# A change to a kernel

A Trainium2 kernel in raw Bass. Each change is traced through the code before it is run; then its result is given, and at the end why.

## The inputs

From the reference program:

~~~python
kernel_name = 'mk_vit_tower_postln_d2_tok_img1024_r4_90ddb8'
~~~

The reference program's inputs, by name, type and shape:

~~~text
x: float32 [64, 3, 128, 128]
L0_tok_Wp: float32 [256, 768]
L0_tok_b: float32 [256]
L0_attn_wq: float32 [256, 256]
L0_attn_wk: float32 [256, 256]
L0_attn_wv: float32 [256, 256]
L0_attn_wo: float32 [256, 256]
L0_ffn_w1: float32 [1024, 256]
L0_ffn_b1: float32 [1024]
L0_ffn_w2: float32 [256, 1024]
L0_ffn_b2: float32 [256]
L1_attn_Wq: float32 [16, 256, 64]
L1_attn_Wk: float32 [16, 256, 64]
L1_attn_Wv: float32 [16, 256, 64]
L1_attn_proj_w: float32 [256, 1024]
L1_attn_proj_b: float32 [256]
L1_ffn_Wg: float32 [8, 256]
L1_ffn_W1: float32 [8, 1024, 256]
L1_ffn_b1: float32 [8, 1024]
L1_ffn_Wo: float32 [256, 512]
L1_ffn_bo: float32 [256]
~~~

## The kernel

This version passes the check below. Parts that the changes do not touch are left out, as marked.

~~~python
from contextlib import ExitStack
import numpy as np
import concourse.bass as bass
from concourse import mybir
F32 = mybir.dt.float32
BF16 = mybir.dt.bfloat16
U32 = mybir.dt.uint32
ALU = mybir.AluOpType
ACT = mybir.ActivationFunctionType
AX = mybir.AxisListType
P = 128
IMAGES, TOK, DIM = 64, 64, 256
# ... lines 13 to 16 left out
DC = DIM // P
# ... lines 18 to 24 left out
EXPERTS, FF = 8, 512
# ... lines 26 to 31 left out
def wait(eng, sem, value):
    if not isinstance(value, int) or value > 0:
        eng.wait_ge(sem, value)
# ... lines 35 to 53 left out
def build(nc, A, out, upto=9):
    ctx = ExitStack()
    with ctx:
# ... lines 57 to 71 left out
        with ExitStack() as mlp:
# ... lines 73 to 76 left out
            embed_and_rotary_attention(nc, A, S)
            if upto >= 2:
                quantised_mlp(nc, A, S)
        if upto >= 3:
            S["h_rows"] = nc.dram_tensor("h_rows", (TOKENS, DIM), F32, kind="Internal").ap()
            S.update(wg=sb("wg", [P, DC * EXPERTS]), logit=sb("logit", [P, TILES, EXPERTS]))
            cross_head_attention(nc, A, S)
        if upto >= 4:
            experts(nc, A, S, out)
        else:
            store_h(nc, S, out)
def store_h(nc, S, out):
    stored = S["sem"]("stored")
    with nc.Block() as block:
        @block.sync
        def _(sp):
            sp.dma_start(out.rearrange("(t p) d -> p t d", p=P), S["h"][:, :, :]).then_inc(stored, 16)
            sp.wait_ge(stored, 16)
def embed_and_rotary_attention(nc, A, S):
# ... lines 96 to 101 left out
    with ExitStack() as c:
# ... lines 103 to 133 left out
        top = sb("top", [P, HEADS0])
# ... lines 135 to 154 left out
        w_hi, w_lo, setup_dve, setup_pool = sem("w_hi"), sem("w_lo"), sem("setup_dve"), sem("setup_pool")
# ... lines 156 to 180 left out
        with nc.Block() as block:
            @block.sync
            def _(sp):
                sp.dma_start(whole["wp"][:, :], A["wp"]).then_inc(weights_in, 16)
                sp.dma_start(patches[:, 0:FIRST, :], A["patches"][:, 0:FIRST, :]).then_inc(first_in, 16)
                for name in ("wqkv", "wo"):
                    sp.dma_start(whole[name][:, :], A[name]).then_inc(weights_in, 16)
                sp.wait_ge(weights_in, 48)
                sp.wait_ge(consts_in, 16 * CONSTANTS)
                for part in range(4):
                    if part >= 2:
                        sp.wait_ge(x_split, 2 * (part - 1) * PT)
                    place = part % 2 * PT
                    skip = FIRST if part == 0 else 0
                    sp.dma_start(patches[:, place + skip:place + PT, :],
                                 A["patches"][:, part * PT + skip:(part + 1) * PT, :]
                                 ).then_inc(patches_in[part], 16)
                    if part == 0:
                        for dst, name in ((w1f, "w1"), (w2f, "w2"), (S["b1"], "b1"), (S["b2"], "b2")):
                            sp.dma_start(dst[:, :], A[name]).then_inc(mlp_in, 16)
            @block.scalar
            def _(act):
                for dst, name in ((ident, "ident"), (posb, "pos"), (tokb, "tok_b"), (rope_c, "rope_c"),
                                  (rope_s, "rope_s"), (mask_f, "mask0")):
                    act.dma_start(dst[:, :], A[name]).then_inc(consts_in, 16)
                act.wait_ge(weights_in, 48)
                for name in ("wp", "wqkv", "wo"):
                    nc.scalar.copy(parts[name][0][:, :], whole[name][:, :]).then_inc(w_hi, 1)
                act.wait_ge(consts_in, 16 * CONSTANTS)
                nc.scalar.copy(mask[:, :], mask_f[:, :])
                nc.scalar.copy(ident_bf[:, :], ident[:, :]).then_inc(w_hi, 1)
# ... lines 212 to 249 left out
            def _(pool):
# ... lines 251 to 265 left out
                def split(t, part):
# ... lines 267 to 270 left out
                    nc.gpsimd.tensor_tensor(x_lo[:, :], src, x_hi[:, :],
                                            ALU.subtract).then_inc(x_split, 1)
# ... lines 273 to 305 left out
            def _(dve):
                dve.wait_ge(weights_in, 48)
                for n, name in enumerate(("wp", "wqkv", "wo")):
                    dve.wait_ge(w_hi, n + 1)
                    nc.vector.tensor_tensor(parts[name][1][:, :], whole[name][:, :], parts[name][0][:, :],
                                            ALU.subtract).then_inc(w_lo, 1)
                dve.wait_ge(consts_in, 16 * CONSTANTS)
                nc.vector.tensor_tensor(posb[:, :], posb[:, :], tokb[:, :], ALU.add).then_inc(setup_dve, 1)
                def largest(n):
                    nc.vector.tensor_reduce(wmax[:, n:n + 1], (w1f, w2f)[n][:, :], AX.X, ALU.max,
# ... lines 316 to 323 left out
                def quantise(n):
# ... lines 325 to 328 left out
                    nc.vector.tensor_scalar(q[:, :, :].rearrange("p a b -> p (a b)"), w[:, :], ROUND, None,
                                            ALU.subtract).then_inc(setup_dve, 1)
# ... lines 331 to 335 left out
                def normalise(t):
                    wait(dve, rstd_ready, 2 * t + 2)
                    nc.vector.tensor_scalar(h[:, t, :], h[:, t, :], mv[:, 0:1], rstd[:, 0:1],
                                            ALU.subtract, ALU.mult).then_inc(ln_ready, 1)
                    wait(dve, ln_ready, t + 1)
                    nc.vector.tensor_reduce(amax[:, bass.ds(t, 1)] if not isinstance(t, int) else amax[:, t:t + 1],
                                            h[:, t, :], AX.X, ALU.max,
                                            apply_absolute_value=True)
                def body(t, par, _):
                    if on(t - 2, N):
                        wait(dve, aT_hi_ready, t - 1)
                        wait(dve, wo_done, t - 2)
                        nc.vector.tensor_tensor(aT_lo[:, :], ps_t[:, 0:DIM], aT_hi[:, :],
                                                ALU.subtract).then_inc(aT_lo_ready, 1)
                    if on(t, N):
                        wait(dve, hT_hi_ready, t + 1)
                        wait(dve, v_done, t)
                        nc.vector.tensor_tensor(hT_lo[:, :], tr[:, :], hT_hi[:, :],
                                                ALU.subtract).then_inc(hT_lo_ready, 1)
                    if on(t - 1, N):
                        s4 = ps_s.rearrange("p bank half (a b) -> p (bank half) a b", b=TOK)
                        t3 = top[:, :].rearrange("p (j a) -> p j a", j=4)
                        wait(dve, scores_done, t)
                        nc.vector.tensor_reduce(t3, s4, AX.X, ALU.max).then_inc(shift_ready, 1)
                        wait(dve, shift_ready, 2 * t - 1)
                        wait(dve, probs_ready, t - 1)
                        nc.vector.tensor_tensor(shifted[:, :].rearrange("p (j a b) -> p j a b", j=4, b=TOK), s4,
                                                t3.unsqueeze(3).to_broadcast([P, 4, 4, TOK]),
                                                ALU.subtract).then_inc(shift_ready, 1)
# ... lines 365 to 426 left out
            def _(pe):
# ... lines 428 to 503 left out
                pe.wait_ge(w_lo, 1)
                embed(0)
                pe.wait_ge(consts_in, 16 * CONSTANTS)
                pe.wait_ge(w_hi, 4)
                pe.wait_ge(w_lo, 3)
# ... lines 509 to 512 left out
def quantised_mlp(nc, A, S):
# ... lines 514 to 519 left out
    with ExitStack() as c:
# ... lines 521 to 540 left out
        def quantise(eng, unit, n):
# ... lines 542 to 546 left out
            unit.tensor_scalar(xq[:, :], rounding[:, :], ROUND, None, ALU.subtract).then_inc(s["xq_ready"], 1)
        with nc.Block() as block:
# ... lines 549 to 576 left out
            def _(dve):
                def scales(col, data, w, mx, all_, done):
                    nc.vector.tensor_reduce(col[:, 0:1], data, AX.X, ALU.max).then_inc(s[mx], 1)
# ... lines 580 to 594 left out
                def largest(n):
                    for f in range(0, HC, 2):
                        wait(dve, s["gelu_ready"], HC * n + f + 2)
                        col = n * 4 + f // 2
                        nc.vector.tensor_reduce(hmax[:, bass.ds(col, 1)], hidden[:, f:f + 2, bass.ts(n, W)],
                                                AX.XY, ALU.max, apply_absolute_value=True).then_inc(s["hmax_ready"], 1)
# ... lines 601 to 627 left out
                def normalise(t):
                    wait(dve, s["mlp_rstd"], 2 * t + 2)
                    nc.vector.tensor_scalar(h[:, t, :], h[:, t, :], mv[:, 0:1], rstd[:, 0:1],
                                            ALU.subtract, ALU.mult).then_inc(s["mlp_norm"], 1)
# ... lines 632 to 697 left out
def cross_head_attention(nc, A, S):
# ... lines 699 to 706 left out
    QKV = 3 * HEADS1 * DK1
    OC = HEADS1 * DK1 // P
    with ExitStack() as c:
# ... lines 710 to 714 left out
        w_hi, w_lo = sb("wqkv1_hi", [P, DC * QKV], BF16), sb("wqkv1_lo", [P, DC * QKV], BF16)
        wp_hi, wp_lo = sb("wp1_hi", [P, OC * DIM], BF16), sb("wp1_lo", [P, OC * DIM], BF16)
        stage = qkv[1][:, :, :, :, :].rearrange("p x g i t -> p (x g i t)")
        stage_w = stage[:, 0:DC * QKV].rearrange("p (kk n) -> p kk n", kk=DC)
        stage_p = stage[:, DC * QKV:DC * QKV + OC * DIM]
        def weights(n, w, p):
            if n == 3:
                return p
            w = w.rearrange("p (kk n) -> p kk n", kk=DC) if len(w.shape) == 2 else w
            return w[:, :, n * QKV // 3:(n + 1) * QKV // 3]
        mask = sb("mask1", [P, 512], BF16)
        mask_f = sb("mask1_f", [P, 512])
        bp = sb("bp", [P, DIM])
        hs = sb("hs", [P, 2, DIM])
        hT_hi = [sb(f"h1T_hi{u}", [P, DC, MACRO], BF16) for u in range(2)]
        hT_lo = [sb(f"h1T_lo{u}", [P, DC, MACRO], BF16) for u in range(2)]
        top = sb("top1", [P, 8])
        sums = sb("sums1", [P, 8])
        inv = sb("inv1", [P, 8])
        shifted = sb("shifted1", [P, 512])
        probs = sb("probs1", [P, 512])
        normed = sb("normed1", [P, 512])
        probsT = sb("probsT1", [P, 512])
        vdiag = sb("vdiag", [P, 8, P])
        oT_hi, oT_lo = sb("oT_hi", [P, OC, P], BF16), sb("oT_lo", [P, OC, P], BF16)
        g_rows, g_rowsT = sb("g_rows", [P, DIM]), sb("g_rowsT", [P, DIM])
        ps_tr = ps("ps_tr1", [P, DC, MACRO])
        ps_p = [ps(f"ps_p{u}", [P, 2, MACRO]) for u in range(2)]
        ps_s = ps("ps_s1", [P, 512])
        ps_t = ps("ps_t1", [P, 512])
        ps_v = ps("ps_v1", [P, 512])
        ps_o = ps("ps_o1", [P, 512])
        ps_y = ps("ps_y1", [P, 512])
# ... lines 748 to 754 stand in the diff
        def rows(m):
            return h[:, 2 * m:2 * m + 2, :] if isinstance(m, int) else h[:, bass.ts(m, 2), :]
        def sequence(eng, body):
            body(0, 0)
            body(1, 1)
            with eng.Fori(1, M // 2 - 1) as pair:
                body(2 * pair, 0)
                body(2 * pair + 1, 1)
            for m in range(M - 2, M + 2):
                body(m, m % 2)
        with nc.Block() as block:
            @block.sync
            def _(sp):
                for n in range(4):
                    if n == 1:
                        sp.dma_start(S["wg"][:, :], A["wg"]).then_inc(s["a1_consts"], 16)
                        sp.dma_start(bp[:, :], A["bp"]).then_inc(s["a1_consts"], 16)
                        sp.dma_start(mask_f[:, :], A["mask1"]).then_inc(s["a1_consts"], 16)
                    sp.dma_start(weights(n, stage_w, stage_p),
                                 weights(n, A["wqkv1"], A["wp1"])).then_inc(w_in[n], 16)
                with sp.Fori(0, TILES) as j:
                    sp.wait_ge(s["a1_norm"], j + 1)
                    sp.dma_start(S["h_rows"][bass.ts(j, P), :], h[:, j, :]).then_inc(s["h_out"], 16)
                sp.wait_ge(s["h_out"], 16 * TILES)
            def slot_index(m, u):
                return 4 * (m - 1) + u
# ... lines 781 to 785 left out
            def _(act):
                def high(n):
                    act.wait_ge(w_in[n], 16)
                    nc.scalar.copy(weights(n, w_hi[:, :], wp_hi[:, :]),
                                   weights(n, stage_w, stage_p)).then_inc(s["a1_w_hi"], 1)
                def transposed(m, par):
                    wait(act, s["a1_tr_done"], m + 1)
                    wait(act, s["proj_done"], R * (m - 1))
                    nc.scalar.copy(hT_hi[par][:, :, :], ps_tr[:, :, :]).then_inc(s["a1_hT_hi"], 1)
                def evacuate(m, par, r):
                    wait(act, s["proj_done"], R * m + r + 1)
                    if r == 0:
                        wait(act, s["a1_vT_done"], 4 * (m - 1))
                        if isinstance(m, int) and m == 1:
                            act.wait_ge(s["a1_w_lo"], 4)
                    i = 4 * (r % 4)
                    nc.scalar.copy(qkv[par][0:64, r // 4, :, i:i + 3:2, :].rearrange("p g a t -> p a g t"),
                                   ps_p[r % 2][0:64, :, :].rearrange("p a (g t) -> p a g t", t=4)
                                   ).then_inc(s["proj_act"], 1)
                def body(m, par):
                    for u in range(4):
                        k = slot_index(m, u)
                        if u % 2 and on(gate_index(m, u - 1), TILES):
                            wait(act, s["g_trans"], gate_index(m, u - 1) + 1)
                            nc.scalar.copy(g_rowsT[:, :], ps_y[:, DIM:2 * DIM]).then_inc(s["g_hT"], 1)
                        if on(m, M):
                            evacuate(m, par, 3 * u)
# ... lines 813 to 819 stand in the diff
                        if on(k - 1, UNITS):
                            wait(act, s["a1_pT_done"], k)
                            wait(act, s["a1_pv"], k - 1)
                            nc.scalar.copy(probsT[:, :], ps_t[:, :]).then_inc(s["a1_pT"], 1)
                        if on(m, M):
                            evacuate(m, par, 3 * u + 1)
                        if on(k - 1, UNITS):
                            wait(act, s["a1_pv"], k)
                            if (u - 1) % 2 == 0:
                                wait(act, s["a1_out"], 2 * m - 3 + (u + 1) // 2)
                            src = ps_o[:, :].rearrange("p (ca m two t) -> p two m ca t", ca=8, two=2, t=4)
                            half = slice(64 * ((u - 1) % 2), 64 * ((u - 1) % 2) + 64)
                            dst = oT_hi[:, :, half].rearrange("p m (ca pp t) -> p pp m ca t", pp=2, t=4)
                            for pp in range(2):
                                for ip in range(2):
                                    ins = nc.scalar.copy(dst[64 * ip:64 * ip + 64, pp], src[64 * pp:64 * pp + 64, ip])
                            ins.then_inc(s["oT_hi_ready"], 1)
                        if on(k, UNITS):
                            wait(act, s["a1_vT_done"], k + 1)
                            wait(act, s["a1_pv"], k)
                            nc.scalar.copy(vdiag[0:64, :, 0:64],
                                           ps_v[0:64, :].rearrange("p (a d) -> p a d", d=64)
                                           ).then_inc(s["vdiag_act"], 1)
                        if on(m, M):
                            evacuate(m, par, 3 * u + 2)
                        if u == 1 and on(m + 1, M):
# ... lines 846 to 888 left out
            def _(dve):
                def low(n):
                    dve.wait_ge(s["a1_w_hi"], n + 1)
                    nc.vector.tensor_tensor(weights(n, w_lo[:, :], wp_lo[:, :]),
                                            weights(n, stage_w, stage_p),
                                            weights(n, w_hi[:, :], wp_hi[:, :]),
                                            ALU.subtract).then_inc(s["a1_w_lo"], 1)
                def transposed(m, par):
                    wait(dve, s["a1_hT_hi"], m + 1)
                    wait(dve, s["proj_done"], R * (m - 1))
                    nc.vector.tensor_tensor(hT_lo[par][:, :, :], ps_tr[:, :, :], hT_hi[par][:, :, :],
                                            ALU.subtract).then_inc(s["a1_hT_lo"], 1)
                def evacuate(m, par, r):
                    wait(dve, s["proj_done"], R * m + r + 1)
                    if r == 0:
                        wait(dve, s["a1_vT_done"], 4 * (m - 1))
                    i = 4 * (r % 4) + 1
                    nc.vector.tensor_copy(qkv[par][0:64, r // 4, :, i:i + 3:2, :].rearrange("p g a t -> p a g t"),
                                          ps_p[r % 2][64:128, :, :].rearrange("p a (g t) -> p a g t", t=4)
                                          ).then_inc(s["proj_dve"], 1)
                def gate(j):
                    wait(dve, s["g_logit"], j + 1)
                    nc.vector.tensor_copy(S["logit"][:, bass.ds(j, 1), :].rearrange("p a e -> p (a e)"),
                                          ps_y[:, DIM:DIM + EXPERTS])
                def body(m, par):
                    for u in range(4):
                        k = slot_index(m, u)
# ... lines 916 to 923 stand in the diff
                                                    ALU.subtract).then_inc(s["a1_shift"], 1)
                        if on(m, M):
                            evacuate(m, par, 3 * u)
                            if isinstance(m, int) and m == 0 and u < 3:
                                low(u + 1)
                        if u % 2 and on(tile_index(m, u), TILES):
                            j = tile_index(m, u)
                            wait(dve, s["a1_out"], j + 1)
                            nc.vector.tensor_tensor(h[:, j, :], ps_y[:, 0:DIM], h[:, j, :],
                                                    ALU.add).then_inc(s["a1_res"], 1)
                            if on(j - 1, TILES):
                                gate(j - 1)
                            wait_apart(dve, s["a1_res"], j + 1)
                            nc.vector.bn_stats(bn[:, :], h[:, j, :]).then_inc(s["a1_var"], 1)
                            wait_apart(dve, s["a1_var"], 2 * j + 1)
                            nc.vector.bn_aggr(mv[:, :], bn[:, :]).then_inc(s["a1_var"], 1)
                        elif u % 2 and on(gate_index(m, u - 1), TILES):
                            gate(gate_index(m, u - 1))
                        if on(k, UNITS):
                            wait(dve, s["a1_probs"], k + 1)
                            nc.vector.tensor_reduce(sums[:, :], probs[:, :].rearrange("p (a b) -> p a b", b=64),
                                                    AX.X, ALU.add).then_inc(s["a1_sum"], 1)
                            wait(dve, s["a1_sum"], k + 1)
                            wait(dve, s["a1_normed"], k)
                            nc.vector.reciprocal(inv[:, :], sums[:, :]).then_inc(s["a1_inv"], 1)
                        if on(m, M):
                            evacuate(m, par, 3 * u + 1)
                        if on(k - 1, UNITS):
# ... lines 952 to 958 left out
                            for pp in range(2):
                                for ip in range(2):
                                    q = slice(64 * ip, 64 * ip + 64)
                                    ins = nc.vector.tensor_tensor(lo[q, pp], src[64 * pp:64 * pp + 64, ip],
                                                                  hi[q, pp], ALU.subtract)
# ... lines 964 to 974 left out
                        if u % 2 and on(tile_index(m, u), TILES):
                            j = tile_index(m, u)
                            wait(dve, s["a1_rstd"], 2 * j + 2)
                            nc.vector.tensor_scalar(h[:, j, :], h[:, j, :], mv[:, 0:1], rstd[:, 0:1],
                                                    ALU.subtract, ALU.mult).then_inc(s["a1_norm"], 1)
# ... lines 980 to 984 left out
            def _(pe):
                def transposes(m):
                    wait(pe, s["hs_ready"], m + 1)
                    wait(pe, s["a1_hT_lo"], m)
                    for j in range(2):
                        for kk in range(DC):
                            ins = nc.tensor.transpose(ps_tr[:, kk, j * P:(j + 1) * P],
                                                      hs[:, j, kk * P:(kk + 1) * P], ident[:, :])
                    ins.then_inc(s["a1_tr_done"], 1)
                def project(m, par, r):
                    if r == 0:
                        wait(pe, s["a1_hT_hi"], m + 1)
                        wait(pe, s["a1_hT_lo"], m + 1)
                    if isinstance(m, int) and m == 0 and r % 4 == 0:
                        pe.wait_ge(s["a1_w_lo"], r // 4 + 1)
                    wait(pe, s["proj_act"], R * m + r - 1)
                    wait(pe, s["proj_dve"], R * m + r - 1)
                    x = [(hT_hi[par][:, kk, :], hT_lo[par][:, kk, :]) for kk in range(DC)]
                    for a in range(2):
                        col = (2 * r + a) * P
                        w = [(w_hi[:, kk * QKV + col:kk * QKV + col + P], w_lo[:, kk * QKV + col:kk * QKV + col + P])
                             for kk in range(DC)]
                        ins = split_matmul(nc, ps_p[r % 2][:, a, :], w, x)
                    ins.then_inc(s["proj_done"], 1)
                def body(m, par):
                    prev = qkv[1 - par]
                    for u in range(4):
                        k = slot_index(m, u)
                        if on(k, UNITS):
                            if isinstance(m, int) and m == 1 and u == 0:
                                pe.wait_ge(s["mask_ready"], 1)
                                pe.wait_ge(s["a1_w_lo"], 4)
# ... lines 1017 to 1023 stand in the diff
                                cc, ab, pp = g // 4, g // 2 % 2, g % 2
                                q, kx = (prev[0:64, x, UG * u + g, :, :].rearrange("p i t -> p (i t)") for x in (0, 1))
                                ins = nc.tensor.matmul(ps_s[64 * ab:64 * ab + 64, (2 * cc + pp) * 64:(2 * cc + pp + 1) * 64],
                                                       q, kx, start=False, stop=g >= UG - 4, skip_group_check=True)
                            ins.then_inc(s["a1_scores"], 1)
                        if on(m, M):
                            project(m, par, 3 * u)
                        if u % 2 and on(gate_index(m, u - 1), TILES):
                            wait(pe, s["g_hT"], gate_index(m, u - 1) + 1)
                            for kk in range(DC):
                                ins = nc.tensor.matmul(ps_y[:, DIM:DIM + EXPERTS], g_rowsT[:, kk * P:(kk + 1) * P],
                                                       S["wg"][:, kk * EXPERTS:(kk + 1) * EXPERTS],
                                                       start=kk == 0, stop=kk == DC - 1)
                            ins.then_inc(s["g_logit"], 1)
                        if u % 2 and on(tile_index(m, u), TILES):
                            j = tile_index(m, u)
                            wait(pe, s["oT_hi_ready"], 2 * j + 2)
                            wait(pe, s["oT_lo_ready"], 2 * j + 2)
                            wait(pe, s["a1_res"], j)
                            split_matmul(nc, ps_y[:, 0:DIM],
                                         [(oT_hi[:, n, :], oT_lo[:, n, :]) for n in range(OC)],
                                         [(wp_hi[:, n * DIM:(n + 1) * DIM], wp_lo[:, n * DIM:(n + 1) * DIM])
                                          for n in range(OC)]).then_inc(s["a1_out"], 1)
                        if on(k - 1, UNITS):
                            wait(pe, s["a1_normed"], k)
                            wait(pe, s["a1_pT"], k - 1)
# ... lines 1050 to 1066 left out
                        if on(k, UNITS):
                            wait(pe, s["vdiag_act"], k)
                            if u == 0:
                                wait(pe, s["proj_act"], R * m)
                                wait(pe, s["proj_dve"], R * m)
                            wait_apart(pe, s["vdiag_dve"], k)
                            for ca in range(8):
                                g = UG * u + 2 * ca
                                ins = nc.tensor.transpose(ps_v[:, ca * 64:(ca + 1) * 64],
                                                          prev[0:64, 2, g:g + 2, :, :].rearrange("p g i t -> p (g i t)"),
                                                          ident[0:64, 0:64])
                            ins.then_inc(s["a1_vT_done"], 1)
                        if on(m, M):
                            project(m, par, 3 * u + 2)
                        if u == 1 and on(m + 1, M):
                            transposes(m + 1)
                        if u % 2 == 0 and on(gate_index(m, u), TILES):
                            wait(pe, s["g_rows"], gate_index(m, u) + 1)
                            for kk in range(DC):
                                ins = nc.tensor.transpose(ps_y[:, DIM + kk * P:DIM + (kk + 1) * P],
                                                          g_rows[:, kk * P:(kk + 1) * P], ident[:, :])
                            ins.then_inc(s["g_trans"], 1)
                transposes(0)
                sequence(pe, body)
def experts(nc, A, S, out):
    h, ident, ident_bf = S["h"], S["ident"], S["ident_bf"]
    bn, mv, rstd, neg_half = S["bn"], S["mv"], S["rstd"], S["neg_half"]
    N = TILES
    E = EXPERTS
    SLOT_TILES = 2 * TOKENS // P + E
# ... lines 1097 to 1102 stand in the diff
    bias_rows = nc.dram_tensor("bias_rows", (3, E * 2 * FF), BF16, kind="Internal").ap()
    with ExitStack() as c:
        def sb(name, shape, dt=F32, cc=c):
            return S["sb"](name, shape, dt, cc)
        w_hi, w_lo = sb("we_hi", [P, E, WCOLS], BF16), sb("we_lo", [P, E, WCOLS], BF16)
        wo_hi, wo_lo = sb("wo2_hi", [P, FC * DIM], BF16), sb("wo2_lo", [P, FC * DIM], BF16)
        bias3 = sb("bias3", [3, E * 2 * FF], BF16)
        ones3 = sb("ones3", [3, P], BF16)
        bo = sb("bo", [P, DIM])
        share = [sb(f"share{n}", [P, N]) for n in range(2)]
        owner = sb("owner", [P, SLOT_TILES], mybir.dt.int32)
# ... lines 1114 to 1120 stand in the diff
                return S["sb"](name, shape, dt, cg)
            stage = gb("stage_we", [P, RING, WCOLS])
            wo_f = gb("wo_f", [P, FC * DIM])
            b1f = gb("b1f", [P, 64])
            b1r = gb("b1r", [P, 64])
            b1p = gb("b1p", [P, 3, 64], BF16)
            lower_f = gb("lower_f", [P, P])
            lower = gb("lower", [P, P], BF16)
            ones = gb("ones", [P, P], BF16)
            count = gb("count", [P, P])
            row = gb("row", [P, 1])
            rank = gb("rank", [P, E])
            tnum = gb("tnum", [P, 2, N])
            big = {n: gb("g_" + n, [P, N, E]) for n in
                   ("p", "d", "pm", "oh0", "oh1", "cum_a", "cum_b", "cnt", "pos", "sel")}
            assigned = gb("assigned", [P, N, E], BF16)
            col = {n: gb("gc_" + n, [P, N]) for n in ("mx", "se", "cm", "v0", "v1", "slotf0", "slotf1", "hi0", "hi1",
                                                 "lo0", "lo1")}
            exp8 = {n: gb("ge_" + n, [P, E]) for n in ("t", "end_a", "end_b", "off")}
            belongs = gb("belongs", [P, SLOT_TILES, E])
            ownf = gb("ownf", [P, SLOT_TILES])
            spare = gb("spare", [P, SLOT_TILES])
            lo1 = [gb(f"lo1{n}", [P, N, P], BF16) for n in range(2)]
            hi1 = [gb(f"hi1{n}", [P, N, 2 * SLOT_TILES], BF16) for n in range(2)]
            ps_pre = S["ps"]("ps_gpre", [P, N * E], F32, cg)
            ps_cnt = S["ps"]("ps_gcnt", [P, N * E], F32, cg)
            ps_inv = S["ps"]("ps_ginv", [P, 2 * SLOT_TILES], F32, cg)
            s = s_gate
            with nc.Block() as block:
                @block.sync
                def _(sp):
                    for dst, name in ((lower_f, "lower"), (b1f, "be"), (count, "count"), (row, "row"),
                                      (rank, "rank"), (tnum, "tnum"), (bo, "bo")):
                        src = A[name].rearrange("p (c n) -> p c n", c=2) if name == "tnum" else A[name]
                        sp.dma_start(dst[:], src).then_inc(s["e_consts"], 16)
# ... lines 1156 to 1164 stand in the diff
                    sp.wait_ge(s["e_bias_dma"], 16)
                    sp.dma_start(bias3[:, :], bias_rows).then_inc(s["e_bias_dma"], 16)
                    sp.wait_ge(s["e_bias_dma"], 32)
                @block.scalar
# ... lines 1169 to 1175 stand in the diff
                    high(0)
                    act.wait_ge(s["e_consts"], 16 * 8)
                    nc.scalar.copy(lower[:, :], lower_f[:, :])
                    nc.scalar.copy(wo_hi[:, :], wo_f[:, :]).then_inc(s["e_wo_hi"], 1)
                    for e in range(1, E):
                        high(e)
                    K = SLOT_TILES
                    for ch in range(2):
                        act.wait_ge(s["g_hi"], ch + 1)
                        act.wait_ge(s["g_hi_high"], ch + 1)
                        nc.scalar.activation(hi1[ch][:, :, K:2 * K], hi1[ch][:, :, K:2 * K], ACT.Copy,
                                             scale=row[:, 0:1]).then_inc(s["g_hi_rest"], 1)
                @block.gpsimd
# ... lines 1189 to 1195 stand in the diff
                    K = SLOT_TILES
                    for ch in range(2):
                        pool.wait_ge(s["g_hi"], ch + 1)
                        nc.gpsimd.tensor_tensor(hi1[ch][:, :, 0:K], hi1[ch][:, :, K:2 * K],
                                                tnum[:, ch, :].unsqueeze(2).to_broadcast([P, N, K]),
                                                ALU.mult).then_inc(s["g_hi_high"], 1)
                @block.tensor
                def _(pe):
                    pe.wait_ge(s["g_pool"], 1)
                    pe.wait_ge(s["e_wo_hi"], 1)
                    pe.wait_ge(s["g_count"], 1)
                    a = assigned[:, :, :].rearrange("p t e -> p (t e)")
                    nc.tensor.matmul(ps_pre[:, :], lower[:, :], a, start=True, stop=True)
                    nc.tensor.matmul(ps_cnt[:, :], ones[:, :], a, start=True, stop=True).then_inc(s["g_count"], 1)
                    for ch in range(2):
                        pe.wait_ge(s["g_lo1"], ch + 1)
                        pe.wait_ge(s["g_hi_rest"], ch + 1)
                        for t in range(N):
                            ins = nc.tensor.matmul(ps_inv[:, :], lo1[ch][:, t, :], hi1[ch][:, t, :],
                                                   start=ch == 0 and t == 0, stop=ch == 1 and t == N - 1)
                        ins.then_inc(s["g_inv"], 1)
                @block.vector
                def _(dve):
                    chain = [0]
                    def link(ins):
                        chain[0] += 1
                        ins.then_inc(s["g_chain"], 1)
                        dve.wait_ge(s["g_chain"], chain[0])
                    def over_e(x):
                        return x[:, :].unsqueeze(2).to_broadcast([P, N, E])
                    def over_t(x):
                        return x[:, :].unsqueeze(1).to_broadcast([P, N, E])
# ... lines 1228 to 1231 left out
                    link(nc.vector.tensor_reduce(col["mx"][:, :], S["logit"][:, :, :], AX.X, ALU.max))
                    tt(full("d"), S["logit"][:, :, :], over_e(col["mx"]), ALU.subtract)
                    dve.wait_ge(s["g_exp"], 1)
                    link(nc.vector.tensor_reduce(col["se"][:, :], full("p"), AX.X, ALU.add))
                    link(nc.vector.reciprocal(col["se"][:, :], col["se"][:, :]))
                    tt(full("p"), full("p"), over_e(col["se"]), ALU.mult)
                    dve.wait_ge(s["e_consts"], 16 * 8)
                    for ch in range(2):
                        pm, oh, v = full("p") if ch == 0 else full("pm"), full(f"oh{ch}"), col[f"v{ch}"]
                        link(nc.vector.tensor_reduce(v[:, :], pm, AX.X, ALU.max))
                        tt(full("sel"), pm, over_e(v), ALU.is_equal)
                        tt(full("sel"), full("sel"), over_t(rank), ALU.mult)
                        link(nc.vector.tensor_reduce(col["cm"][:, :], full("sel"), AX.X, ALU.max))
# ... lines 1245 to 1252 left out
                    nc.vector.tensor_tensor(assigned[:, :, :], full("oh0"), full("oh1"), ALU.add
                                            ).then_inc(s["g_count"], 1)
                    dve.wait_ge(s["e_consts"], 16 * 8)
                    small = 0
                    for part in range(3):
                        src = b1f if part == 0 else b1r
                        nc.vector.tensor_copy(b1p[:, part, :], src[:, :]).then_inc(s["e_small"], 1)
                        small += 1
                        dve.wait_ge(s["e_small"], small)
                        if part < 2:
                            nc.vector.tensor_tensor(b1r[:, :], src[:, :], b1p[:, part, :],
                                                    ALU.subtract).then_inc(s["e_small"], 1)
                            small += 1
                            dve.wait_ge(s["e_small"], small)
                    dve.wait_ge(s["e_wo_hi"], 1)
                    nc.vector.tensor_tensor(wo_lo[:, :], wo_f[:, :], wo_hi[:, :], ALU.subtract).then_inc(s["e_small"], 1)
                    dve.wait_ge(s["g_count"], 2)
# ... lines 1270 to 1281 left out
                    link(nc.vector.tensor_scalar(t8, t8, ROUND, None, ALU.subtract))
                    x, y = "t", "end_a"
                    step = 1
                    while step < E:
                        nc.vector.tensor_copy(exp8[y][:, 0:step], exp8[x][:, 0:step])
                        tt(exp8[y][:, step:E], exp8[x][:, step:E], exp8[x][:, 0:E - step], ALU.add)
# ... lines 1288 to 1290 left out
                    tt(exp8["off"][:, :], end[:, :], t8, ALU.subtract)
                    link(nc.vector.tensor_scalar(exp8["off"][:, :], exp8["off"][:, :], float(P), None, ALU.mult))
                    tt(full("pos"), big[a][:, :, :], full("cnt"), ALU.subtract)
                    tt(full("pos"), full("pos"), over_t(exp8["off"]), ALU.add)
                    tt(full("pos").rearrange("p t e -> p (t e)"), ps_pre[:, :],
                       full("pos").rearrange("p t e -> p (t e)"), ALU.add)
                    tt(belongs[:, :, :], end[:, :].unsqueeze(1).to_broadcast([P, SLOT_TILES, E]),
                       count[:, 0:SLOT_TILES].unsqueeze(2).to_broadcast([P, SLOT_TILES, E]), ALU.is_le)
                    link(nc.vector.tensor_reduce(ownf[:, :], belongs[:, :, :], AX.X, ALU.add))
                    link(nc.vector.tensor_scalar(owner[:, :], ownf[:, :], float(E - 1), None, ALU.min))
                    for ch in range(2):
                        sf, hi, lo = col[f"slotf{ch}"][:, :], col[f"hi{ch}"], col[f"lo{ch}"]
                        tt(full("sel"), full(f"oh{ch}"), full("pos"), ALU.mult)
                        link(nc.vector.tensor_reduce(sf, full("sel"), AX.X, ALU.add))
                        link(nc.vector.tensor_scalar(hi[:, :], sf, 1.0 / P, -63.5 / P, ALU.mult, ALU.add))
                        link(nc.vector.tensor_scalar(hi[:, :], hi[:, :], ROUND, None, ALU.add))
                        link(nc.vector.tensor_scalar(hi[:, :], hi[:, :], ROUND, None, ALU.subtract))
                        nc.vector.scalar_tensor_tensor(lo[:, :], hi[:, :], -float(P), sf, ALU.mult,
                                                       ALU.add).then_inc(s["g_lo"], 1)
                        dve.wait_ge(s["g_lo"], ch + 1)
                    K = SLOT_TILES
                    for ch in range(2):
                        nc.vector.tensor_tensor(hi1[ch][:, :, K:2 * K],
                                                count[:, 0:K].unsqueeze(1).to_broadcast([P, N, K]),
                                                col[f"hi{ch}"][:, :].unsqueeze(2).to_broadcast([P, N, K]),
                                                ALU.is_equal).then_inc(s["g_hi"], 1)
                        nc.vector.tensor_tensor(lo1[ch][:, :, :],
# ... lines 1318 to 1323 stand in the diff
                    number, empty, high = ownf, belongs[:, :, 0], belongs[:, :, 1]
                    dve.wait_ge(s["g_inv"], 2)
                    link(nc.vector.tensor_scalar(number[:, :], ps_inv[:, 0:K], float(P), None, ALU.mult))
                    tt(number[:, :], ps_inv[:, K:2 * K], number[:, :], ALU.add)
                    nc.vector.tensor_scalar(high, number[:, :], float(TOKENS) + 0.5, -float(TOKENS),
                                            ALU.is_gt, ALU.mult)
                    link(nc.vector.tensor_scalar(empty, number[:, :], 0.5, None, ALU.is_lt))
                    tt(spare[:, :], spare[:, :], empty, ALU.mult)
                    nc.vector.tensor_tensor(dest[:, :], number[:, :], spare[:, :], ALU.add)
                    tt(number[:, :], number[:, :], high, ALU.add)
                    nc.vector.tensor_scalar(source[:, :], number[:, :], 1.0, 0.0, ALU.subtract,
                                            ALU.max).then_inc(s["e_small"], 1)
        slot_tiles(nc, S, c, dict(
            h_rows=h_rows, y_rows=y_rows, w_hi=w_hi, w_lo=w_lo, wo_hi=wo_hi, wo_lo=wo_lo, bias3=bias3, ones3=ones3,
            bo=bo, owner=owner, source=source, dest=dest, tiles=SLOT_TILES, wcols=WCOLS, fc=FC))
        combine(nc, S, c, out, y_rows, share)
def slot_tiles(nc, S, c0, G):
    ident = S["ident"]
    n_tiles, FC = G["tiles"], G["fc"]
    with ExitStack() as c:
        def sb(name, shape, dt=F32):
            return S["sb"](name, shape, dt, c)
        index = [sb(f"index{u}", [P, 1], U32) for u in range(2)]
        y_index = [sb(f"y_index{u}", [P, 1], U32) for u in range(2)]
        x = [sb(f"x_rows{u}", [P, DIM]) for u in range(2)]
        xT_hi, xT_lo = sb("xT_hi", [P, DIM], BF16), sb("xT_lo", [P, DIM], BF16)
        sig = sb("sig", [P, FF])
# ... lines 1351 to 1361 left out
        with nc.Block() as block:
# ... lines 1363 to 1404 left out
            def _(dve):
                def low(i):
                    wait(dve, s["m_xT_hi"], i + 1)
                    nc.vector.tensor_tensor(xT_lo[:, :], ps_x[:, :], xT_hi[:, :],
                                            ALU.subtract).then_inc(s["m_xT_lo"], 1)
# ... lines 1410 to 1413 left out
                def step(i, u, pair):
# ... lines 1415 to 1423 left out
                    nc.vector.tensor_tensor(gT_lo[:, :], ps_g[:, :], gT_hi[:, :],
                                            ALU.subtract).then_inc(s["m_gT_lo"], 1)
# ... lines 1426 to 1429 left out
            def _(pe):
# ... lines 1431 to 1444 left out
                def step(i, u, pair):
# ... lines 1446 to 1450 left out
                    for half, dst in ((1, ps_b), (0, ps_a)):
                        ww = []
                        for k in range(DC):
                            off = k * 2 * FF + half * FF
                            ww.append(tuple(w[:, bass.ds(e, 1), off:off + FF].rearrange("p a n -> p (a n)")
                                            for w in (G["w_hi"], G["w_lo"])))
# ... lines 1457 to 1473 left out
def combine(nc, S, c0, out, y_rows, share):
    h = S["h"]
    N = TILES // 2
    with ExitStack() as c:
# ... lines 1478 to 1490 left out
        with nc.Block() as block:
# ... lines 1492 to 1512 left out
            def _(dve):
# ... lines 1514 to 1536 left out
                def finish(n, u, pair):
                    wait(dve, s["c_rstd"], 2 * n + 2)
                    wait(dve, s[f"c_out{u}"], 16 * pair)
                    for t in range(2):
                        ins = nc.vector.tensor_scalar(final[u][:, t, :], mixed[u][:, t, :], mv[u][:, t, 0:1],
                                                      rstd[u][:, t:t + 1], ALU.subtract, ALU.mult)
# ... lines 1543 to 1546 left out
            def _(sp):
                def step(n, u, pair):
                    wait(sp, s["c_final"], n + 1)
                    sp.dma_start(out_rows[:, bass.ds(n, 1), :, :].rearrange("p a t d -> p (a t) d"),
                                 final[u][:, :, :]).then_inc(s[f"c_out{u}"], 16)
                in_pairs(sp, step, N)
                for u in range(2):
                    sp.wait_ge(s[f"c_out{u}"], 16 * (N // 2))
# ... lines 1555 to 1585 left out
def _layout(i):
    x = i["x"].reshape(IMAGES, 3, 8, 16, 8, 16).transpose(0, 2, 4, 3, 5, 1).reshape(TOKENS, PATCH)
    a = {
# ... lines 1589 to 1603 left out
        "we": np.ascontiguousarray(i["L1_ffn_W1"].transpose(0, 2, 1).reshape(EXPERTS, DC, P, 2 * FF)
# ... lines 1605 to 1625 left out
~~~

## The check

Each version is built for the chip and then run in the instruction-level simulator with its race detector on. The run must end, and the outputs must be finite and agree with the reference within bounds. A version can fail by a data race, a semaphore race, a deadlock, NaN or inf, wrong values, a read of memory that it has not written, or a refusal by the build. The simulator fills memory that was never written with NaN and refuses most reads of bytes that still belong to an earlier tile.

## Change 1, to the kernel above

~~~diff
--- before.py
+++ after.py
@@ -748,7 +748,7 @@
         w_in = [S["sem"](f"a1_w_in{n}") for n in range(4)]
         s = {n: S["sem"](n) for n in (
             "a1_consts", "mask_ready", "h_out", "a1_w_hi", "a1_w_lo", "a1_zero", "hs_ready", "hb_ready", "a1_tr_done",
-            "a1_hT_hi", "a1_hT_lo", "proj_done", "proj_act", "proj_dve", "a1_scores", "a1_top", "a1_shift",
+            "a1_hT_hi", "a1_hT_lo", "proj_done", "proj_act", "proj_dve", "a1_scores", "a1_shift",
             "a1_probs", "a1_sum", "a1_inv", "a1_normed", "a1_pT_done", "a1_pT", "a1_vT_done", "vdiag_act",
             "vdiag_dve", "a1_pv", "oT_hi_ready", "oT_lo_ready", "a1_out", "a1_res", "a1_var",
             "a1_rstd", "a1_norm", "g_rows", "g_trans", "g_hT", "g_logit")}
@@ -813,7 +813,7 @@
                             if isinstance(m, int) and m == 0 and u < 3:
                                 high(u + 1)
                         if on(k, UNITS):
-                            wait(act, s["a1_shift"], k + 1)
+                            wait(act, s["a1_shift"], 2 * k + 2)
                             wait(act, s["a1_normed"], k)
                             nc.scalar.activation(probs[:, :], shifted[:, :], ACT.Exp,
                                                  scale=float(DK1) ** -0.5).then_inc(s["a1_probs"], 1)
@@ -916,8 +916,8 @@
                         s3 = ps_s[:, :].rearrange("p (a b) -> p a b", b=64)
                         if on(k, UNITS):
                             wait(dve, s["a1_scores"], k + 1)
-                            nc.vector.tensor_reduce(top[:, :], s3, AX.X, ALU.max).then_inc(s["a1_top"], 1)
-                            wait(dve, s["a1_top"], k + 1)
+                            nc.vector.tensor_reduce(top[:, :], s3, AX.X, ALU.max).then_inc(s["a1_shift"], 1)
+                            wait(dve, s["a1_shift"], 2 * k + 1)
                             wait(dve, s["a1_probs"], k)
                             nc.vector.tensor_tensor(shifted[:, :].rearrange("p (a b) -> p a b", b=64), s3,
                                                     top[:, :].unsqueeze(2).to_broadcast([P, 8, 64]),
@@ -1017,7 +1017,7 @@
                             if u == 0:
                                 wait(pe, s["proj_act"], R * (m - 1) + 8)
                                 wait(pe, s["proj_dve"], R * (m - 1) + 8)
-                            wait(pe, s["a1_shift"], k)
+                            wait(pe, s["a1_shift"], 2 * k)
                             nc.tensor.matmul(ps_s[:, :], ident_bf[:, :], mask[:, :], start=True, stop=False,
                                              skip_group_check=True)
                             for g in range(UG):
@@ -1097,6 +1097,7 @@
     FC = FF // P
     WCOLS = DC * 2 * FF
     RING = 4
+    DVE_SHARE = 2
     h_rows = S["h_rows"]
     PAIR_ROWS = 1 + 2 * TOKENS
     y_rows = nc.dram_tensor("y_rows", (PAIR_ROWS + SLOT_TILES * P, DIM), F32, kind="Internal").ap()
@@ -1114,7 +1115,7 @@
         source = sb("source", [P, SLOT_TILES], U32)
         dest = sb("dest", [P, SLOT_TILES], U32)
         s_gate = {n: S["sem"](n) for n in (
-            "e_consts", "e_w_in", "e_w_hi", "e_w_lo", "e_small", "e_bias_dma", "g_exp", "g_chain", "g_pool", "g_count", "g_lo", "g_lo1", "g_hi", "g_hi_high",
+            "e_consts", "e_w_in0", "e_w_in1", "e_w_hi", "e_w_lo", "e_small", "e_bias_dma", "g_exp", "g_chain", "g_pool", "g_count", "g_lo", "g_lo1", "g_hi", "g_hi_high",
             "g_hi_rest", "e_wo_hi", "g_inv")}
         with ExitStack() as cg:
             def gb(name, shape, dt=F32):
@@ -1156,9 +1157,9 @@
                     for e in range(E):
                         if e >= RING:
                             sp.wait_ge(s["e_w_lo"], e - RING + 1)
-                        if e:
-                            sp.wait_ge(s["e_w_in"], 16 * e)
-                        sp.dma_start(stage[:, e % RING, :], A["we"][:, e, :]).then_inc(s["e_w_in"], 16)
+                        if e >= 2:
+                            sp.wait_ge(s[f"e_w_in{e % 2}"], 16 * (e // 2))
+                        sp.dma_start(stage[:, e % RING, :], A["we"][:, e, :]).then_inc(s[f"e_w_in{e % 2}"], 16)
                     sp.wait_ge(s["e_small"], 5)
                     sp.dma_start(bias_rows.rearrange("n (p f) -> p n f", p=P), b1p[:, :, :]
                                  ).then_inc(s["e_bias_dma"], 16)
@@ -1169,7 +1170,7 @@
                 def _(act):
                     act.dma_start(wo_f[:, :], A["wo2"]).then_inc(s["e_consts"], 16)
                     def high(e):
-                        act.wait_ge(s["e_w_in"], 16 * (e + 1))
+                        act.wait_ge(s[f"e_w_in{e % 2}"], 16 * (e // 2 + 1))
                         nc.scalar.copy(w_hi[:, e, :], stage[:, e % RING, :]).then_inc(s["e_w_hi"], 1)
                     act.wait_ge(s["g_chain"], 2)
                     nc.scalar.activation(big["p"][:, :, :], big["d"][:, :, :], ACT.Exp).then_inc(s["g_exp"], 1)
@@ -1189,7 +1190,7 @@
                 def _(pool):
                     nc.gpsimd.memset(ones[:, :], 1.0)
                     nc.gpsimd.memset(ones3[:, :], 1.0).then_inc(s["g_pool"], 1)
-                    for e in range(E):
+                    for e in range(E - DVE_SHARE):
                         pool.wait_ge(s["e_w_hi"], e + 1)
                         nc.gpsimd.tensor_tensor(w_lo[:, e, :], stage[:, e % RING, :], w_hi[:, e, :],
                                                 ALU.subtract).then_inc(s["e_w_lo"], 1)
@@ -1318,6 +1319,10 @@
                                                 count[:, :].unsqueeze(1).to_broadcast([P, N, P]),
                                                 col[f"lo{ch}"][:, :].unsqueeze(2).to_broadcast([P, N, P]),
                                                 ALU.is_equal).then_inc(s["g_lo1"], 1)
+                    for e in range(E - DVE_SHARE, E):
+                        dve.wait_ge(s["e_w_hi"], e + 1)
+                        nc.vector.tensor_tensor(w_lo[:, e, :], stage[:, e % RING, :], w_hi[:, e, :],
+                                                ALU.subtract).then_inc(s["e_w_lo"], 1)
                     link(nc.vector.tensor_scalar(spare[:, :], count[:, 0:K], float(P), row[:, 0:1],
                                                  ALU.mult, ALU.add))
                     link(nc.vector.tensor_scalar(spare[:, :], spare[:, :], float(2 * TOKENS), None, ALU.add))
~~~

### Trace

1. The hunks, in order.
 - Hunk 1 drops the semaphore `a1_top`.
 - Hunk 2 moves the ACT wait before Exp from `k + 1` to `2 * k + 2` on `a1_shift`.
 - Hunk 3 makes the DVE reduce into `top` increment `a1_shift`, and DVE then waits for `2 * k + 1`.
 - Hunk 4 moves the PE wait before the mask matmul into `ps_s` to `2 * k`.
 - Hunk 5 adds `DVE_SHARE = 2`.
 - Hunk 6 splits `e_w_in` into `e_w_in0` and `e_w_in1`.
 - Hunk 7 adapts the SP loads of `stage` to the two semaphores.
 - Hunk 8 adapts the ACT wait in `high(e)`.
 - Hunk 9 shortens the Pool loop over `w_lo` to e = 0..5.
 - Hunk 10 adds DVE subtractions for e = 6, 7, incrementing `e_w_lo`.

2. Does `a1_shift` count correctly? For unit k, DVE issues the reduce (+1) and then the subtract (+1), both on one engine. At k = 0 the values are 1 and 2. DVE waits for 1 before the subtract reads `top`, and ACT waits for 2 before Exp reads `shifted`. At k = 1 they are 3 and 4, with waits 3 and 4. At k = 10 they are 21 and 22. The general form `2k+1`, `2k+2` holds for the last unit as well.

3. Can a reduce's increment meet a wait meant for a subtract? For unit k, DVE waits `a1_scores` at k + 1. PE reaches that increment only after `wait(pe, s["a1_shift"], 2 * k)`, so both increments of unit k - 1 have landed before the next reduce. The second increment of unit k follows `wait(dve, s["a1_shift"], 2 * k + 1)`. The sequence is therefore fully ordered. The value 2k + 2 can come only from the subtract.

4. Is PE's overwrite of `ps_s` still protected? `wait(pe, s["a1_shift"], 2 * k)` requires unit k - 1's subtract, the last printed reader of `s3`. `top` is rewritten after the same point. A use of `a1_top` or `a1_shift` in left-out lines cannot be seen, and nothing printed still names `a1_top`.

5. Split load semaphores: are two DMAs ever in flight on one? For e = 0 and 1 there is no such wait. For e = 2, SP waits `e_w_in0` at 16, so load 0 has landed. For e = 3 it waits `e_w_in1` at 16. For e = 6 it waits `e_w_in0` at 48 (loads 0, 2, 4). For e = 7 it waits `e_w_in1` at 48 (loads 1, 3, 5). Each semaphore has one load in flight. ACT waits 16 for e = 0 and 1, 32 for 2 and 3, and 64 for 6 and 7. The Trainium skill's DMA page warns that two in-flight DMAs sharing a semaphore can satisfy a wait early; `16 * (e // 2)` prevents that here.

6. Are the new DVE operands legal and written? `w_lo[:, e, :]` is BF16 in SBUF, `stage[:, e % RING, :]` is F32 and `w_hi[:, e, :]` is BF16, all starting at partition 0. `dve.wait_ge(s["e_w_hi"], e + 1)` gives 7 and 8, met after ACT has copied experts 6 and 7, and ACT itself waited for those loads. The read data exist. Pool no longer writes those two slices, so the outputs are disjoint.

7. Is there a cycle? DVE at e = 6 needs ACT `high(6)`, which needs load 6, which needs `e_w_lo` at 3, which Pool supplies from e = 0, 1, 2. Those need only `e_w_hi` 1..3. ACT's early wait on `g_chain` 2 and its later waits on `g_hi` are fed by DVE instructions before the new loop. Load 7 needs `e_w_lo` at 4, which Pool's e = 3 can supply. PE's `g_inv` depends on `g_hi_rest` and `g_lo1`, both signalled after increments that precede the new DVE code. No deadlock follows.

8. `e_w_lo` now has two incrementing engines. Its printed waiter is SP: `sp.wait_ge(s["e_w_lo"], e - RING + 1)`, with values 1, 2, 3, 4 for e = 4, 5, 6, 7. Each value is meant to say that Pool finished reading the ring slot about to be overwritten. For e = 4, 5 and 6, no DVE increment can exist yet: DVE's first needs `e_w_hi` at 7, hence load 6, hence value 3. Those three waits can only be met by Pool.

9. For e = 7 the wait is 4. It should mean that Pool has completed expert 3, whose source is `stage[:, 3, :]`, and load 7 writes the same slot 3. Which increment can be the fourth? After Pool's e = 0, 1, 2 the value is 3. SP issues load 6 into slot 2, `e_w_in0` reaches 64, ACT runs `high(6)` and `e_w_hi` reaches 7. DVE then subtracts expert 6 and adds one to `e_w_lo`, making 4. Is Pool's e = 3 required on this path?

10. Following the edges: `high(6)` needs load 6 and ACT's own order, which covers `high(3..5)` but not Pool's e = 3. SP's `e_w_in1` at 48 covers load 5, which needed `e_w_lo` at 2. DVE's earlier waits (`g_count`, `e_consts`, `e_wo_hi`, `g_exp`, own chains) name no Pool subtraction; PE's `g_pool` comes from the memsets before the Pool loop. Pool's `g_hi_high` is waited on by ACT only after all `high(e)`. So nothing printed orders DVE's expert 6 after Pool's expert 3; lines 1270 to 1281 are not shown, but they precede this code.

11. The wait at 4 can therefore be met by either Pool's fourth or DVE's first increment. In the second case load 7 overwrites slot 3 while Pool may still read it for expert 3. By likely timing Pool is ahead: after Pool's e = 2 the DVE path still needs a whole 1 MiB load, an ACT copy of 2048 columns and a DVE subtract, against one Pool subtract of about 4.5 µs by the skill's GPSIMD figure. Values may thus come out right, but the order is not established by any semaphore.

12. The remaining places: DVE's two increments (e = 6, 7) are also unordered with Pool's for e = 4, 5, but no further printed wait uses a value above 4. The later `spare` code and `slot_tiles` come after on DVE or in a later block.

13. Weighing: the `a1_shift` merge and the two load semaphores hold. The fault is the shared `e_w_lo`, where SP's wait for 4 can be satisfied by DVE's increment instead of Pool's. The semaphore ambiguity is the fault itself; the overwrite of slot 3 is its consequence on some schedules only. The forecast is a semaphore race reported by the race detector.

Verdict before the run: it fails with a semaphore race (chance of passing: 14 in 100).

### Result

The version failed with a semaphore race.

~~~text
SemaphoreRace: DVE (I-8209) increments semaphore 213:e_w_lo from 6 to 7 and is not ordered after SP (I-7939)'s wait for it >= 4, which can be met by Pool (I-7987) (incremented it to 4) and also by this update: on hardware the wait may pass after either.
~~~

## Trying a fix

Steps 9 to 11 found this fault. In the message, Pool (I-7987) is expert 3's subtraction, SP (I-7939) the wait for 4 before load 7, and DVE (I-8209), counting 6 to 7, expert 6's. A repair must leave `e_w_lo` to Pool; `g_chain` costs no new semaphore.

~~~diff
--- before.py
+++ after.py
@@ -1322,6 +1322,6 @@
                     for e in range(E - DVE_SHARE, E):
                         dve.wait_ge(s["e_w_hi"], e + 1)
-                        nc.vector.tensor_tensor(w_lo[:, e, :], stage[:, e % RING, :], w_hi[:, e, :],
-                                                ALU.subtract).then_inc(s["e_w_lo"], 1)
+                        link(nc.vector.tensor_tensor(w_lo[:, e, :], stage[:, e % RING, :], w_hi[:, e, :],
+                                                     ALU.subtract))
                     link(nc.vector.tensor_scalar(spare[:, :], count[:, 0:K], float(P), row[:, 0:1],
                                                  ALU.mult, ALU.add))
~~~

Only Pool now increments `e_w_lo`, so SP's wait for 4 means expert 3's slot was read. `link` counts both DVE subtractions on `g_chain` and waits for each, and the later links follow from the same counter. ACT's wait for 2 on `g_chain` remains safe, because the added increments come after those it counted. The remaining risk is a left-out waiter for all eight counts of `e_w_lo`, or a later hidden fault; neither looks likely. Chance of passing: 91 in 100.

The patched version passed the check.

The run confirms that the patched version meets the check; it was not run on a chip. The patch cures the fault by leaving `e_w_lo` to Pool among the printed lines. `link` also makes DVE wait for each of its two subtractions, which the fault did not need. Nor must a repair leave `e_w_lo` to Pool, as the try says: a DVE wait for `e_w_lo` at 4 before expert 6's subtraction would also order DVE's increments after those that SP's wait counts. That repair was not run. The `a1_shift` merge and the split loads stay, but no run tested either alone.

## Why change 1 failed

The rule, as the message applies it: an increment that a wait for at least a count did not count, but by which the wait can also be met, must be ordered after that wait, or after the increments that it counted.

In the passing kernel before the change, Pool's loop was the only printed source of `e_w_lo`, and one engine's increments in program order made the fourth mean expert 3.

A chip could be harmed, since the wait would accept DVE's increment while Pool still reads slot 3. It needs Pool to lag by a load, an ACT copy and a DVE subtract, so it is likely rare; not run.

The trace in hindsight. The forecast was right. Steps 9 and 10 decided it, and they hold.

Step 10 partly rests on left-out DVE lines, which it says; the result settles that doubt, since the check found no order there either. Step 11's "Pool is ahead" was a timing estimate; the run agrees, since Pool had made all six of its increments before DVE's first. The message raises nothing against the `a1_shift` merge or the split load semaphores, and the patched version keeps both.

To carry over. When part of a loop moves to a second engine that keeps incrementing the same semaphore, check every wait on it: can the new engine's increment make up the count before the old engine's intended one, and does any edge order it after that wait or after the increments that the wait counted?
